# A change to a kernel

A Trainium2 kernel in Tile for eight cores. Each change is traced through the code before it is run; then its result is given, and at the end why.

## The inputs

From the reference program:

~~~python
kernel_name = 'mk_decoder_postln_d1_seqx_r4_1b0175'
~~~

The reference program's inputs, by name, type and shape, before any split over the cores:

~~~text
x: bfloat16 [8, 256, 512]
ctx_2048: bfloat16 [8, 256, 512]
L0_attn_w_qkv: bfloat16 [1536, 512]
L0_attn_w_proj: bfloat16 [512, 512]
L0_xattn_ssm_kernel: bfloat16 [32, 512]
L0_xattn_D: bfloat16 [32]
L0_ffn_router_w: bfloat16 [8, 512]
L0_ffn_wg: bfloat16 [8, 512, 352]
L0_ffn_wu: bfloat16 [8, 512, 352]
L0_ffn_wd: bfloat16 [8, 352, 512]
L0_ffn_sg: bfloat16 [512, 704]
L0_ffn_su: bfloat16 [512, 704]
L0_ffn_sd: bfloat16 [704, 512]
~~~

## The kernel

This version passes the check below.

~~~python
import ml_dtypes
import numpy as np
from concourse import bass, mybir
F32 = mybir.dt.float32
BF = mybir.dt.bfloat16
OP = mybir.AluOpType
AF = mybir.ActivationFunctionType
AX = mybir.AxisListType
MAGIC = 12582912.0
NEG = -1.0e30
ALL = ("core_a", "core_b", "hbm")
def input_shard_spec():
    return {
        "x": (ALL, None, None),
        "ctx_2048": (None, ALL, None),
        "L0_attn_w_qkv": (ALL, None),
        "L0_attn_w_proj": (ALL, None),
        "L0_xattn_ssm_kernel": (ALL, None),
        "L0_xattn_D": (ALL,),
    }
def _consts():
    ident = np.eye(128, dtype=np.float32)
    q = np.arange(128)
    m_nm = np.where(q[None, :] <= q[:, None], 0.0, NEG)
    maskz = np.concatenate([np.zeros((128, 128)), m_nm], 1)
    m_mn = m_nm.T
    sel = np.zeros((128, 4, 128))
    for g in range(4):
        for hq in range(4):
            sel[32 * g + hq, hq, :] = 1.0
    cls = np.zeros((128, 2))
    cls[:96, 0] = 1.0
    cls[96:, 1] = 1.0
    cbf = np.concatenate([ident, maskz, m_mn, sel.reshape(128, 512)], 1)
    gs = np.zeros((128, 3584))
    gs[8, :704] = 1.0
    for e in range(8):
        gs[e, 704 + 352 * e:704 + 352 * (e + 1)] = 1.0
    inv = np.array([1.0 / (1536 * 512), 1.0 / (512 * 512)])
    c32 = np.concatenate([cls, 0.5 * cls, np.tile(inv, (128, 1))], 1)
    return cbf.astype(ml_dtypes.bfloat16), gs.astype(ml_dtypes.bfloat16), c32.astype(np.float32)
def kernel(tc, ins, outs):
    nc = tc.nc
    x_d = ins["x"]
    ctx_d = ins["ctx_2048"]
    out_d = outs[0]
    V, S, T, G = nc.vector, nc.scalar, nc.tensor, nc.gpsimd
    cbf_np, gs_np, c32_np = _consts()
    cbf_d = nc.inline_tensor(cbf_np, name="cbf")
    gs_d = nc.inline_tensor(gs_np[0:9].copy(), name="gsel")
    c32_d = nc.inline_tensor(c32_np, name="c32")
    from contextlib import ExitStack
    with ExitStack() as es:
        sb = es.enter_context(tc.sbuf_pool(name="sb", bufs=1))
        wk = es.enter_context(tc.sbuf_pool(name="wk", bufs=2))
        dr = es.enter_context(tc.tile_pool(name="dr", bufs=1, space=bass.MemoryType.DRAM))
        sm = es.enter_context(tc.psum_pool(name="sm", bufs=4))
        _n = [0]
        def st(shape, dt, name):
            return sb.tile(shape, dt, name=name)
        def wt(shape, dt, tag, bufs=2):
            _n[0] += 1
            return wk.tile(shape, dt, name=f"{tag}_{_n[0]}", tag=tag, bufs=bufs)
        def ps(shape, dt=F32):
            _n[0] += 1
            return sm.tile(shape, dt, name=f"ps_{_n[0]}", tag="s")
        every1 = st([128, 8, 1], F32, "every1")
        early = tc.sbuf_pool(name="early", bufs=1)
        ea = early.__enter__()
        def et(shape, dt, name):
            return ea.tile(shape, dt, name=name)
        WQ = et([128, 4, 8, 192], BF, "WQ")
        WP = st([128, 4, 8, 64], BF, "WP")
        Z = st([128, 8, 1024], BF, "Z")
        ccx = tc.collective(replica_groups=[list(range(8))], sems=4,
                            shared_outs=[every1[:], WQ[:], WP[:], Z[:]])
        cc = ccx.__enter__()
        Wn = et([128, 2, 512], BF, "Wn")
        nc.sync.dma_start(out=Wn[0:96, :, :], in_=ins["L0_attn_w_qkv"].rearrange("(t p) f -> p t f", p=96))
        S.dma_start(out=Wn[96:128, :, :], in_=ins["L0_attn_w_proj"].rearrange("(t p) f -> p t f", p=32))
        kp = et([4, 640], BF, "kp")
        dd = et([4, 1], BF, "dd")
        V.memset(kp[:, 0:128], 0.0)
        nc.sync.dma_start(out=kp[:, 128:640], in_=ins["L0_xattn_ssm_kernel"][:, :])
        S.dma_start(out=dd[:], in_=ins["L0_xattn_D"].rearrange("(p o) -> p o", o=1))
        X = st([128, 2, 512], BF, "X")
        nc.sync.dma_start(out=X[:], in_=x_d[0, :, :].rearrange("(t p) f -> p t f", p=128))
        cb = st([128, 1024], BF, "cb")
        G.dma_start(out=cb[:], in_=cbf_d[:, :])
        c32 = st([128, 6], F32, "c32")
        G.dma_start(out=c32[:], in_=c32_d[:, :])
        ident = cb[:, 0:128]
        maskz = cb[:, 128:384]
        maskT = cb[:, 384:512]
        sel = cb[:, 512:1024].rearrange("p (a m) -> p a m", a=4)
        warm = st([128, 1], F32, "warm")
        V.memset(warm[:], 0.0)
        S.activation(warm[:], warm[:], AF.Exp)
        CT = et([128, 2, 512], BF, "CT")
        ctx_v = ctx_d.rearrange("(t b) r l -> t b r l", t=2)
        for t in range(2):
            S.dma_start(out=CT[:, t, :], in_=ctx_v[t].rearrange("b r l -> (b r) l"))
        rw = et([8, 512], BF, "rw")
        nc.sync.dma_start(out=rw[:], in_=ins["L0_ffn_router_w"][:, :])
        ones = st([128, 128], F32, "ones")
        V.memset(ones[:], 1.0)
        mhalf = st([128, 1], F32, "mhalf")
        G.memset(mhalf[:], -0.5)
        V.tensor_add(kp[:, 128:129], kp[:, 128:129], dd[:])
        scr = dr.tile([4, 640], BF, name="scr")
        nc.sync.dma_start(out=scr[:, :], in_=kp[:])
        TP = et([128, 4, 512], BF, "TP")
        base = scr[:, :]
        nc.sync.dma_start(out=TP[:], in_=bass.AP(base.tensor, base.offset + 1, [[1, 128], [640, 4], [1, 512]]))
        bulks = []
        def bulk(out, in_):
            i = nc.sync.dma_start(out=out, in_=in_)
            if len(bulks) >= 3:
                tc.add_manual_dep(i.ins, bulks[-3].ins.name,
                                  mybir.DependencyInfo(mybir.DependencyClass.Sync, mybir.DependencyReason.DATA),
                                  reason="pace bulk loads")
            bulks.append(i)
            return i
        pa = st([128, 2], F32, "pa")
        V.tensor_reduce(out=pa[:, 0:1], in_=Wn[:, 0, :], axis=AX.X, op=OP.add, apply_absolute_value=True)
        jnk = et([128, 512], BF, "jnk")
        S.activation(jnk[:], Wn[:, 1, :], AF.Abs, accum_out=pa[:, 1:2])
        WT = et([128, 4, 256], BF, "WT")
        wtp = ps([128, 4, 2, 128], BF)
        for c in range(4):
            for t in range(2):
                T.transpose(wtp[:, c, t, :], Wn[:, t, c * 128:(c + 1) * 128], ident)
        S.copy(WT[:, :, 0:192].rearrange("p c (t q) -> p c t q", t=2), wtp[:, :, :, 0:96])
        S.copy(WT[:, :, 192:256].rearrange("p c (t q) -> p c t q", t=2), wtp[:, :, :, 96:128])
        pb = st([128, 1], F32, "pb")
        V.tensor_add(pb[:], pa[:, 0:1], pa[:, 1:2])
        n1 = cc.remote_dma_broadcast_einops(every1[:], pb[:], remote_sem=cc.sems[0], repeat="R p f -> S p R f")
        cc.wait_inc(cc.sems[0], n1, acquire=[every1[:]], expected_ns=2500)
        tot = st([128, 1], F32, "tot")
        V.tensor_reduce(out=tot[:], in_=every1.rearrange("p r c -> p c r"), axis=AX.X, op=OP.add)
        P2 = st([128, 2], F32, "P2")
        V.tensor_scalar(P2[:], c32[:, 0:2], tot[:, 0:1], None, op0=OP.mult)
        pp = ps([128, 2])
        T.matmul(pp[:], lhsT=ones[:], rhs=P2[:], start=True, stop=True)
        mean = st([128, 2], F32, "mean")
        V.tensor_tensor(mean[:], pp[:], c32[:, 4:6], op=OP.mult)
        V.tensor_scalar(mean[:], mean[:], 1e-5, None, op0=OP.max)
        th2 = st([128, 4], F32, "th2")
        V.tensor_scalar(th2[:, 0:2], mean[:], 0.5, None, op0=OP.mult)
        V.tensor_scalar(th2[:, 2:4], mean[:], -0.5, None, op0=OP.mult)
        qsc = st([128, 1], F32, "qsc")
        V.tensor_scalar(qsc[:], mean[:, 0:1], mean[:, 0:1], 32.0 ** -0.5, op0=OP.mult, op1=OP.mult)
        am = st([128, 2], F32, "am")
        V.tensor_reduce(out=am[:], in_=X[:], axis=AX.X, op=OP.max, apply_absolute_value=True)
        V.tensor_scalar(am[:], am[:], 1e-5, 1.0 / 127.0, op0=OP.max, op1=OP.mult)
        ams = st([128, 2], F32, "ams")
        V.reciprocal(ams[:], am[:])
        XQ = et([128, 2, 512], BF, "XQ")
        for t in range(2):
            y = wt([128, 512], F32, "yq")
            S.activation(y[:], X[:, t, :], AF.Copy, bias=MAGIC, scale=ams[:, t:t + 1])
            V.tensor_scalar(XQ[:, t, :], y[:], MAGIC, am[:, t:t + 1], op0=OP.subtract, op1=OP.mult)
        XT = et([128, 4, 256], BF, "XT")
        xtp = ps([128, 4, 256], BF)
        for t in range(2):
            for c in range(4):
                T.transpose(xtp[:, c, t * 128:(t + 1) * 128], XQ[:, t, c * 128:(c + 1) * 128], ident)
        V.tensor_copy(XT[:], xtp[:])
        SQ = et([128, 4, 192], BF, "SQ")
        SP = et([128, 4, 64], BF, "SP")
        tl = et([128, 4, 192], BF, "tl")
        tl2 = et([128, 4, 64], BF, "tl2")
        for (dst, lo, w, k) in ((SQ, tl, WT[:, :, 0:192], 0), (SP, tl2, WT[:, :, 192:256], 1)):
            V.tensor_scalar(dst[:], w, th2[:, k:k + 1], None, op0=OP.is_gt)
            V.tensor_scalar(lo[:], w, th2[:, 2 + k:3 + k], None, op0=OP.is_lt)
            V.tensor_sub(dst[:], dst[:], lo[:])
        n2 = cc.remote_dma_broadcast_einops(WQ[:], SQ[:], remote_sem=cc.sems[1], repeat="R p c f -> S p c R f")
        cc.wait_inc(cc.sems[1], n2, acquire=[WQ[:]], expected_ns=7000)
        n3 = cc.remote_dma_broadcast_einops(WP[:], SP[:], remote_sem=cc.sems[2], repeat="R p c f -> S p c R f")
        cc.wait_inc(cc.sems[2], n3, acquire=[WP[:]], expected_ns=8000)
        WQf = WQ.rearrange("p c r f -> p c (r f)")
        WPf = WP.rearrange("p c r f -> p c (r f)")
        WG = st([128, 4, 3584], BF, "WG")
        WU = st([128, 4, 3584], BF, "WU")
        G.memset(WG[:, :, 3520:3584], 0.0)
        G.memset(WU[:, :, 3520:3584], 0.0)
        def gu(e):
            o = 704 + 352 * e
            bulk(WG[:, :, o:o + 352], ins["L0_ffn_wg"][e].rearrange("(c p) h -> p c h", p=128))
            bulk(WU[:, :, o:o + 352], ins["L0_ffn_wu"][e].rearrange("(c p) h -> p c h", p=128))
        for c in range(2):
            bulk(WG[:, 2 * c:2 * c + 2, 0:704], ins["L0_ffn_sg"][256 * c:256 * c + 256, :].rearrange("(c p) h -> p c h", p=128))
            bulk(WU[:, 2 * c:2 * c + 2, 0:704], ins["L0_ffn_su"][256 * c:256 * c + 256, :].rearrange("(c p) h -> p c h", p=128))
        for e in range(3):
            gu(e)
        cT = et([128, 4, 4, 8, 8], BF, "cT")
        CR = et([128, 2, 512], BF, "CR")
        for t in range(2):
            G.tensor_copy(CR[:, t].rearrange("p (m l) -> p m l", m=4), CT[:, t].rearrange("p (m l) -> p m l", m=4)[:, :, ::-1])
        for t in range(2):
            p = ps([128, 4, 4, 32], BF)
            for m in range(4):
                T.transpose(p[:, m].rearrange("p b r -> p (b r)"), CR[:, t, m * 128:(m + 1) * 128], ident)
            for m in range(4):
                V.tensor_copy(cT[:, m, :, :, 4 * t:4 * t + 4].rearrange("p h i b -> p (h i) b"), p[:, m].rearrange("p b r -> p r b"))
        ZS = et([128, 8, 4, 64, 4], BF, "ZS")
        for hh in range(4):
            _n[0] += 1
            KV = ea.tile([128, 4, 8, 8, 8], BF, name=f"KV{hh}", tag="KV", bufs=2)
            for m in range(4):
                c = cT[:, m, hh]
                V.tensor_tensor(KV[:, m], c[:, :, None, :].to_broadcast([128, 8, 8, 8]),
                                c[:, None, :, :].to_broadcast([128, 8, 8, 8]), op=OP.mult)
            for lt in range(4):
                p = ps([128, 64, 8])
                for m in range(lt + 1):
                    T.matmul(p.rearrange("p a b -> p (a b)"), lhsT=TP[:, hh, (lt - m) * 128:(lt - m + 1) * 128],
                             rhs=KV[:, m].rearrange("p j i b -> p (j i b)"), start=m == 0, stop=m == lt)
                S.copy(ZS[:, :, lt, :, hh].rearrange("p b a -> p a b"), p[:])
        n4 = cc.remote_dma_broadcast_einops(Z[:], ZS.rearrange("p b t a h -> p b (t a h)"),
                                            remote_sem=cc.sems[3], rearrange="R p S f -> S p R f")
        cc.wait_inc(cc.sems[3], n4, acquire=[Z[:]], expected_ns=9000)
        QK = st([128, 8, 256], BF, "QK")
        VV = st([128, 2, 16, 33], BF, "VV")
        G.memset(VV[:, :, :, 32:33], 1.0)
        for o2 in range(4):
            p = ps([128, 2, 256])
            for oo in range(2):
                o = 2 * o2 + oo
                for c in range(4):
                    T.matmul(p[:, oo, :], lhsT=WQf[:, c, o * 128:(o + 1) * 128], rhs=XT[:, c, :], start=c == 0, stop=c == 3)
            if o2 < 2:
                S.activation(QK[:, 2 * o2:2 * o2 + 2, :], p[:], AF.Copy, scale=qsc[:, 0:1])
            else:
                V.tensor_copy(QK[:, 2 * o2:2 * o2 + 2, :], p[:])
        for t in range(2):
            p = ps([128, 512])
            for c in range(4):
                T.matmul(p[:], lhsT=XT[:, c, t * 128:(t + 1) * 128], rhs=WQf[:, c, 1024:1536], start=c == 0, stop=c == 3)
            S.activation(VV[:, t, :, 0:32], p.rearrange("p (h d) -> p h d", d=32), AF.Copy, scale=mean[:, 0:1])
        NM = [st([128, 4, 32], BF, f"NM{t}") for t in range(2)]
        MT = [st([128, 128], BF, f"MT{t}") for t in range(2)]
        PT = {(t, m): st([128, 4, 4, 128], BF, f"PT{t}{m}") for t in range(2) for m in range(t + 1)}
        OQ = [None, None]
        osc = [st([128, 1], F32, f"osc{t}") for t in range(2)]
        for t in range(2):
            G.memset(NM[t][:], 0.0)
        with tc.psum_pool(name="big", bufs=2) as big:
            def pbig(shape):
                _n[0] += 1
                return big.tile(shape, F32, name=f"pb_{_n[0]}", tag="b")
            def qs(g, hq, t):
                return QK[32 * g:32 * g + 32, hq, t * 128:(t + 1) * 128]
            def ks(g, hq, m):
                return QK[32 * g:32 * g + 32, 4 + hq, m * 128:(m + 1) * 128]
            for t in range(2):
                ns = slice(t * 128, (t + 1) * 128)
                if t == 0:
                    for gp in range(2):
                        p = pbig([128, 2, 4, 128])
                        for gg in range(2):
                            T.matmul(p[:, gg], lhsT=ident, rhs=maskz[:, None, 128:256].to_broadcast([128, 4, 128]), start=True, stop=False, skip_group_check=True)
                        for hq in range(4):
                            for gg in range(2):
                                g = 2 * gp + gg
                                T.matmul(p[:, gg, hq, :], lhsT=qs(g, hq, 0), rhs=ks(g, hq, 0), start=False, stop=True, skip_group_check=True)
                        V.tensor_reduce(out=NM[0][:, 2 * gp:2 * gp + 2, 0:4], in_=p[:], axis=AX.X, op=OP.max, negate=True)
                else:
                    for g in range(4):
                        p = pbig([128, 4, 256])
                        for hb in range(2):
                            T.matmul(p[:, 2 * hb:2 * hb + 2, :], lhsT=ident, rhs=maskz[:, None, :].to_broadcast([128, 2, 256]), start=True, stop=False, skip_group_check=True)
                        for hq in range(4):
                            T.matmul(p[:, hq, :], lhsT=qs(g, hq, 1), rhs=QK[32 * g:32 * g + 32, 4 + hq, :], start=False, stop=True, skip_group_check=True)
                        V.tensor_reduce(out=NM[1][:, g, 0:4], in_=p[:], axis=AX.X, op=OP.max, negate=True)
                mtp = ps([128, 128], BF)
                T.transpose(mtp[:], NM[t].rearrange("p g r -> p (g r)"), ident)
                V.tensor_copy(MT[t][:], mtp[:])
                for m in range(t + 1):
                    for gp in range(2):
                        p = pbig([128, 2, 4, 128])
                        if m == t:
                            for gg in range(2):
                                T.matmul(p[:, gg], lhsT=ident, rhs=maskT[:, None, :].to_broadcast([128, 4, 128]), start=True, stop=False, skip_group_check=True)
                        for hq in range(4):
                            for gg in range(2):
                                g = 2 * gp + gg
                                T.matmul(p[:, gg, hq, :], lhsT=ks(g, hq, m), rhs=qs(g, hq, t), start=m != t, stop=False, skip_group_check=True)
                                T.matmul(p[:, gg, hq, :], lhsT=sel[32 * g:32 * g + 32, hq, :], rhs=MT[t][32 * g:32 * g + 32, :], start=False, stop=True, skip_group_check=True)
                        S.activation(PT[(t, m)][:, 2 * gp:2 * gp + 2], p[:], AF.Exp)
                po = pbig([128, 2, 512])
                for h in range(16):
                    o = po[:, h // 8, (h % 8) * 33:(h % 8) * 33 + 33]
                    for m in range(t + 1):
                        T.matmul(o, lhsT=PT[(t, m)][:, h % 4, h // 4, :], rhs=VV[:, m, h, :], start=m == 0, stop=m == t)
                pov = po[:, :, 0:264].rearrange("p b (k d) -> p b k d", d=33)
                rs = wt([128, 2, 8], F32, "rs")
                V.reciprocal(rs[:], pov[:, :, :, 32])
                oo = wt([128, 512], F32, "oo")
                V.tensor_tensor(oo.rearrange("p (b k d) -> p b k d", b=2, k=8), pov[:, :, :, 0:32],
                                rs[:, :, :, None].to_broadcast([128, 2, 8, 32]), op=OP.mult)
                om = wt([128, 1], F32, "om")
                V.tensor_reduce(out=om[:], in_=oo[:], axis=AX.X, op=OP.max, apply_absolute_value=True)
                V.tensor_scalar(om[:], om[:], 1e-5, 1.0 / 127.0, op0=OP.max, op1=OP.mult)
                os_ = wt([128, 1], F32, "os")
                V.reciprocal(os_[:], om[:])
                V.tensor_scalar(osc[t][:], om[:], mean[:, 1:2], None, op0=OP.mult)
                yo = wt([128, 512], F32, "yq")
                V.tensor_scalar(yo[:], oo[:], os_[:, 0:1], MAGIC, op0=OP.mult, op1=OP.add)
                oq = wt([128, 512], BF, "oq")
                V.tensor_scalar(oq[:], yo[:], MAGIC, None, op0=OP.subtract)
                OQ[t] = oq
        rwT = st([128, 4, 8], BF, "rwT")
        rp = ps([128, 4, 8], BF)
        for c in range(4):
            T.transpose(rp[:, c, :], rw[:, c * 128:(c + 1) * 128], ident[0:8, 0:8])
        V.tensor_copy(rwT[:], rp[:])
        ccx.__exit__(None, None, None)
        early.__exit__(None, None, None)
        late = es.enter_context(tc.sbuf_pool(name="late", bufs=1, reuse_waits="tile"))
        FO = [late.tile([128, 8, 512], BF, name=f"FO{t}") for t in range(2)]
        cc = es.enter_context(tc.collective(replica_groups=[list(range(8))], sems=2,
                                            shared_outs=[FO[0][:], FO[1][:]]))
        WD = late.tile([128, 28, 512], BF, name="WD")
        G.memset(WD[64:128, 27, :], 0.0)
        sd = ins["L0_ffn_sd"]
        wdf = ins["L0_ffn_wd"].rearrange("e h d -> (e h) d")
        bulk(WD[:, 0:3, :], sd[0:384, :].rearrange("(k p) d -> p k d", p=128))
        bulk(WD[:, 3:5, :], sd[384:640, :].rearrange("(k p) d -> p k d", p=128))
        bulk(WD[0:64, 5, :], sd[640:704, :])
        bulk(WD[64:128, 5, :], wdf[0:64, :])
        def down(a, b):
            bulk(WD[:, a:b, :], wdf[a * 128 - 704:b * 128 - 704, :].rearrange("(k p) d -> p k d", p=128))
        down(6, 9)
        down(9, 12)
        gu(3)
        down(12, 15)
        gu(4)
        down(15, 18)
        gu(5)
        down(18, 21)
        gu(6)
        down(21, 24)
        gu(7)
        down(24, 27)
        bulk(WD[0:64, 27, :], wdf[27 * 128 - 704:2816, :])
        GS = late.tile([128, 3584], BF, name="GS")
        G.memset(GS[:], 0.0)
        G.dma_start(out=GS[0:9, :], in_=gs_d[:, :])
        def layernorm(dst, src):
            s6 = wt([128, 6], F32, "s6")
            V.bn_stats(s6[:], src)
            mv = wt([128, 2], F32, "mv")
            V.bn_aggr(mv[:], s6[:])
            ve = wt([128, 1], F32, "ve")
            V.tensor_scalar(ve[:], mv[:, 1:2], 1e-5, None, op0=OP.add)
            rstd = wt([128, 1], F32, "rstd")
            G.tensor_tensor(rstd[:], ve[:], mhalf[:], op=OP.pow)
            V.tensor_scalar(dst, src, mv[:, 0:1], rstd[:, 0:1], op0=OP.subtract, op1=OP.mult)
        X2T, GT = [], []
        for t in range(2):
            otp = ps([128, 4, 128], BF)
            for c in range(4):
                T.transpose(otp[:, c, :], OQ[t][:, c * 128:(c + 1) * 128], ident)
            oT = wt([128, 4, 128], BF, "oT")
            S.copy(oT[:], otp[:])
            pr = ps([128, 512])
            for c in range(4):
                T.matmul(pr[:], lhsT=oT[:, c, :], rhs=WPf[:, c, :], start=c == 0, stop=c == 3)
            r1 = wt([128, 512], F32, "r1")
            V.scalar_tensor_tensor(r1[:], pr[:], osc[t][:, 0:1], X[:, t, :], op0=OP.mult, op1=OP.add)
            x1 = wt([128, 512], BF, "x1")
            layernorm(x1[:], r1[:])
            xp = ps([128, 4, 16, 8], BF)
            for c in range(4):
                T.transpose(xp[:, c].rearrange("p h i -> p (h i)"), x1[:, c * 128:(c + 1) * 128], ident)
            Q = wt([128, 4, 8, 16], BF, "Q")
            V.tensor_copy(Q[:, 0:2], xp[:, 0:2].rearrange("p l h i -> p l i h"))
            S.copy(Q[:, 2:4], xp[:, 2:4].rearrange("p l h i -> p l i h"))
            pd = wt([128, 4, 8, 8, 16], BF, "pd", bufs=1)
            for s in range(4):
                qv = Q[:, :, :, 4 * s:4 * s + 4].rearrange("p l i h -> p (l i) h")
                V.tensor_tensor(pd[:, :, :, :, 4 * s:4 * s + 4].rearrange("p l i j h -> p (l i) j h"),
                                Z[:, 4 * t + s, :].rearrange("p (a j h) -> p a j h", j=8, h=4),
                                qv[:, :, None, :].to_broadcast([128, 32, 8, 4]), op=OP.mult)
            r2 = ps([128, 512])
            for c in range(4):
                o = r2[:, c * 128:(c + 1) * 128]
                T.matmul(o, lhsT=Q[:, c].rearrange("p i h -> p (i h)"), rhs=ident, start=True, stop=False)
                for i in range(8):
                    T.matmul(o, lhsT=pd[:, c, i].rearrange("p j h -> p (j h)"), rhs=ident, start=False, stop=i == 7)
            x2 = wt([128, 512], BF, "x2")
            layernorm(x2[:], r2[:])
            yp = ps([128, 4, 8, 16], BF)
            for c in range(4):
                T.transpose(yp[:, c].rearrange("p j h -> p (j h)"), x2[:, c * 128:(c + 1) * 128], ident)
            x2T = wt([128, 4, 128], BF, "x2T")
            V.tensor_copy(x2T.rearrange("p c (h j) -> p c h j", j=8), yp.rearrange("p c j h -> p c h j"))
            X2T.append(x2T)
            pl = ps([128, 8])
            for c in range(4):
                T.matmul(pl[:], lhsT=x2T[:, c, :], rhs=rwT[:, c, :], start=c == 0, stop=c == 3)
            lg = wt([128, 8], F32, "lg")
            V.tensor_copy(lg[:], pl[:])
            top = wt([128, 8], F32, "top")
            V.max(top[:], lg[:])
            nmx = wt([128, 1], F32, "nmx")
            V.tensor_scalar(nmx[:], top[:, 0:1], -0.5, None, op0=OP.mult)
            th = wt([128, 8], F32, "th")
            S.activation(th[:], lg[:], AF.Tanh, bias=nmx[:, 0:1], scale=0.5)
            den = wt([128, 8], F32, "den")
            V.tensor_scalar(den[:], th[:], -1.0, 1.0, op0=OP.mult, op1=OP.add)
            V.reciprocal(den[:], den[:])
            ex = wt([128, 8], F32, "ex")
            z8 = wt([128, 2], F32, "z8")
            V.scalar_tensor_tensor(ex[:], th[:], 1.0, den[:], op0=OP.add, op1=OP.mult, accum_out=z8[:, 0:1])
            em = wt([128, 8], F32, "em")
            V.scalar_tensor_tensor(em[:], lg[:], top[:, 1:2], ex[:], op0=OP.is_ge, op1=OP.mult, accum_out=z8[:, 1:2])
            gd = wt([128, 1], F32, "gd")
            V.tensor_scalar(gd[:], z8[:, 0:1], 1e-20, z8[:, 1:2], op0=OP.mult, op1=OP.add)
            V.reciprocal(gd[:], gd[:])
            gm = st([128, 128], BF, f"gm{t}")
            G.memset(gm[:, 8:128], 0.0)
            G.memset(gm[:, 8:9], 1.0)
            V.tensor_scalar(gm[:, 0:8], em[:], gd[:, 0:1], None, op0=OP.mult)
            gp_ = ps([128, 128], BF)
            T.transpose(gp_[:], gm[:], ident)
            gT = wt([128, 128], BF, "gT")
            V.tensor_copy(gT[:], gp_[:])
            GT.append(gT)
        with tc.psum_pool(name="ff", bufs=2) as ff:
            for t in range(2):
                y = ps([128, 512])
                for c in range(4):
                    T.matmul(y[:, c * 128:(c + 1) * 128], lhsT=X2T[t][:, c, :], rhs=ident, start=c == 0, stop=False, skip_group_check=True)
                for k in range(7):
                    pg = ff.tile([128, 4, 128], F32, name=f"pg{t}{k}", tag="pg")
                    pu = ff.tile([128, 4, 128], F32, name=f"pu{t}{k}", tag="pu")
                    for (pt, w) in ((pg, WG), (pu, WU)):
                        for q in range(4):
                            ch = 4 * k + q
                            for c in range(4):
                                T.matmul(pt[:, q, :], lhsT=w[:, c, ch * 128:(ch + 1) * 128], rhs=X2T[t][:, c, :], start=c == 0, stop=c == 3)
                    sg = wt([128, 4, 128], BF, "sg", bufs=3)
                    S.activation(sg[:], pg[:], AF.Silu)
                    hh_ = wt([128, 4, 128], BF, "hh", bufs=3)
                    if k == 0:
                        V.tensor_tensor(hh_[:], sg[:], pu[:], op=OP.mult)
                    else:
                        gb = ps([128, 4, 128])
                        for q in range(4):
                            ch = 4 * k + q
                            T.matmul(gb[:, q, :], lhsT=GS[:, ch * 128:(ch + 1) * 128], rhs=GT[t][:], start=True, stop=True)
                        s2 = wt([128, 4, 128], BF, "s2", bufs=3)
                        V.tensor_tensor(s2[:], sg[:], gb[:], op=OP.mult)
                        V.tensor_tensor(hh_[:], s2[:], pu[:], op=OP.mult)
                    for q in range(4):
                        ch = 4 * k + q
                        T.matmul(y[:], lhsT=hh_[:, q, :], rhs=WD[:, ch, :], start=False, stop=ch == 27, skip_group_check=True)
                x3 = wt([128, 512], BF, "x3")
                layernorm(x3[:], y[:])
                n5 = cc.remote_dma_broadcast_einops(FO[t][:], x3[:], remote_sem=cc.sems[t], repeat="R p f -> S p R f")
                cc.wait_inc(cc.sems[t], n5, acquire=[FO[t][:]])
                nc.sync.dma_start(out=out_d[:, t * 128:(t + 1) * 128, :].rearrange("r p f -> p r f"), in_=FO[t][:])
~~~

## The check

Each version is built for the chip and then run in the instruction-level simulator with its race detector on. The run must end, and the outputs must be finite and agree with the reference within bounds. A version can fail by a data race, a semaphore race, a deadlock, NaN or inf, wrong values, a read of memory that it has not written, or a refusal by the build. The simulator fills memory that was never written with NaN and refuses most reads of bytes that still belong to an earlier tile. Tile gives a tile its slot at its first write; tiles of one tag take their slots in the order in which the code first writes them, while other ready work may be reordered; a deadlock over slots is found when the kernel is built. The race detector takes semaphore waits and drains, with what follows from them, as order. Queue order serves between TensorE's matmuls and transposes, except in the row-tile case below; on another engine it does not order a compute instruction's write after an earlier compute instruction's read, whatever the distance. It also counts as data races, when nothing orders them, two engines on one PSUM bank and 32-partition quadrant, reads included; two matmuls from different row tiles of one tiling mode into one bank and quadrant; and two Pool instructions in which different Q7 cores both read or both write the same 16 partitions, the cores being counted from each operand's start partition. A wait on an engine's compute instruction covers its earlier compute instructions. Most reads of SBUF or PSUM bytes last written under another tensor's name are refused, padding included.

## Change 1, to the kernel above

~~~diff
--- before.py
+++ after.py
@@ -78,15 +78,17 @@
         Wn = et([128, 2, 512], BF, "Wn")
         nc.sync.dma_start(out=Wn[0:96, :, :], in_=ins["L0_attn_w_qkv"].rearrange("(t p) f -> p t f", p=96))
         S.dma_start(out=Wn[96:128, :, :], in_=ins["L0_attn_w_proj"].rearrange("(t p) f -> p t f", p=32))
+        cb = st([128, 1024], BF, "cb")
+        nc.sync.dma_start(out=cb[:], in_=cbf_d[:, :])
+        CT = et([128, 2, 512], BF, "CT")
+        S.dma_start(out=CT[:], in_=ctx_d.rearrange("(t b) r l -> (b r) t l", t=2))
         kp = et([4, 640], BF, "kp")
         dd = et([4, 1], BF, "dd")
         V.memset(kp[:, 0:128], 0.0)
-        nc.sync.dma_start(out=kp[:, 128:640], in_=ins["L0_xattn_ssm_kernel"][:, :])
-        S.dma_start(out=dd[:], in_=ins["L0_xattn_D"].rearrange("(p o) -> p o", o=1))
         X = st([128, 2, 512], BF, "X")
         nc.sync.dma_start(out=X[:], in_=x_d[0, :, :].rearrange("(t p) f -> p t f", p=128))
-        cb = st([128, 1024], BF, "cb")
-        G.dma_start(out=cb[:], in_=cbf_d[:, :])
+        S.dma_start(out=kp[:, 128:640], in_=ins["L0_xattn_ssm_kernel"][:, :])
+        G.dma_start(out=dd[:], in_=ins["L0_xattn_D"].rearrange("(p o) -> p o", o=1))
         c32 = st([128, 6], F32, "c32")
         G.dma_start(out=c32[:], in_=c32_d[:, :])
         ident = cb[:, 0:128]
@@ -96,12 +98,8 @@
         warm = st([128, 1], F32, "warm")
         V.memset(warm[:], 0.0)
         S.activation(warm[:], warm[:], AF.Exp)
-        CT = et([128, 2, 512], BF, "CT")
-        ctx_v = ctx_d.rearrange("(t b) r l -> t b r l", t=2)
-        for t in range(2):
-            S.dma_start(out=CT[:, t, :], in_=ctx_v[t].rearrange("b r l -> (b r) l"))
         rw = et([8, 512], BF, "rw")
-        nc.sync.dma_start(out=rw[:], in_=ins["L0_ffn_router_w"][:, :])
+        G.dma_start(out=rw[:], in_=ins["L0_ffn_router_w"][:, :])
         ones = st([128, 128], F32, "ones")
         V.memset(ones[:], 1.0)
         mhalf = st([128, 1], F32, "mhalf")
@@ -134,6 +132,7 @@
         S.copy(WT[:, :, 192:256].rearrange("p c (t q) -> p c t q", t=2), wtp[:, :, :, 96:128])
         pb = st([128, 1], F32, "pb")
         V.tensor_add(pb[:], pa[:, 0:1], pa[:, 1:2])
+        CR = et([128, 2, 512], BF, "CR")
         n1 = cc.remote_dma_broadcast_einops(every1[:], pb[:], remote_sem=cc.sems[0], repeat="R p f -> S p R f")
         cc.wait_inc(cc.sems[0], n1, acquire=[every1[:]], expected_ns=2500)
         tot = st([128, 1], F32, "tot")
@@ -168,18 +167,24 @@
         V.tensor_copy(XT[:], xtp[:])
         SQ = et([128, 4, 192], BF, "SQ")
         SP = et([128, 4, 64], BF, "SP")
+        thi = et([128, 4, 192], BF, "thi")
+        thi2 = et([128, 4, 64], BF, "thi2")
         tl = et([128, 4, 192], BF, "tl")
         tl2 = et([128, 4, 64], BF, "tl2")
-        for (dst, lo, w, k) in ((SQ, tl, WT[:, :, 0:192], 0), (SP, tl2, WT[:, :, 192:256], 1)):
-            V.tensor_scalar(dst[:], w, th2[:, k:k + 1], None, op0=OP.is_gt)
+        for (dst, hi, lo, w, k) in ((SQ, thi, tl, WT[:, :, 0:192], 0), (SP, thi2, tl2, WT[:, :, 192:256], 1)):
+            V.tensor_scalar(hi[:], w, th2[:, k:k + 1], None, op0=OP.is_gt)
             V.tensor_scalar(lo[:], w, th2[:, 2 + k:3 + k], None, op0=OP.is_lt)
-            V.tensor_sub(dst[:], dst[:], lo[:])
+            V.tensor_tensor(dst[:], hi[:], lo[:], op=OP.subtract)
         n2 = cc.remote_dma_broadcast_einops(WQ[:], SQ[:], remote_sem=cc.sems[1], repeat="R p c f -> S p c R f")
         cc.wait_inc(cc.sems[1], n2, acquire=[WQ[:]], expected_ns=7000)
         n3 = cc.remote_dma_broadcast_einops(WP[:], SP[:], remote_sem=cc.sems[2], repeat="R p c f -> S p c R f")
         cc.wait_inc(cc.sems[2], n3, acquire=[WP[:]], expected_ns=8000)
         WQf = WQ.rearrange("p c r f -> p c (r f)")
         WPf = WP.rearrange("p c r f -> p c (r f)")
+        GS = st([128, 3584], BF, "GS")
+        for i in range(7):
+            G.memset(GS[:, 512 * i:512 * i + 512], 0.0)
+        G.dma_start(out=GS[0:9, :], in_=gs_d[:, :])
         WG = st([128, 4, 3584], BF, "WG")
         WU = st([128, 4, 3584], BF, "WU")
         G.memset(WG[:, :, 3520:3584], 0.0)
@@ -194,9 +199,8 @@
         for e in range(3):
             gu(e)
         cT = et([128, 4, 4, 8, 8], BF, "cT")
-        CR = et([128, 2, 512], BF, "CR")
-        for t in range(2):
-            G.tensor_copy(CR[:, t].rearrange("p (m l) -> p m l", m=4), CT[:, t].rearrange("p (m l) -> p m l", m=4)[:, :, ::-1])
+        for t in range(2):
+            V.tensor_copy(CR[:, t].rearrange("p (m l) -> p m l", m=4), CT[:, t].rearrange("p (m l) -> p m l", m=4)[:, :, ::-1])
         for t in range(2):
             p = ps([128, 4, 4, 32], BF)
             for m in range(4):
@@ -238,6 +242,50 @@
             for c in range(4):
                 T.matmul(p[:], lhsT=XT[:, c, t * 128:(t + 1) * 128], rhs=WQf[:, c, 1024:1536], start=c == 0, stop=c == 3)
             S.activation(VV[:, t, :, 0:32], p.rearrange("p (h d) -> p h d", d=32), AF.Copy, scale=mean[:, 0:1])
+        rwT = st([128, 4, 8], BF, "rwT")
+        rp = ps([128, 4, 8], BF)
+        for c in range(4):
+            T.transpose(rp[:, c, :], rw[:, c * 128:(c + 1) * 128], ident[0:8, 0:8])
+        V.tensor_copy(rwT[:], rp[:])
+        ccx.__exit__(None, None, None)
+        early.__exit__(None, None, None)
+        late = es.enter_context(tc.sbuf_pool(name="late", bufs=1, reuse_waits="tile"))
+        FO = [late.tile([128, 8, 512], BF, name=f"FO{t}") for t in range(2)]
+        cc = es.enter_context(tc.collective(replica_groups=[list(range(8))], sems=2,
+                                            shared_outs=[FO[0][:], FO[1][:]]))
+        WD = late.tile([128, 28, 512], BF, name="WD")
+        G.memset(WD[64:128, 27, :], 0.0)
+        sd = ins["L0_ffn_sd"]
+        wdf = ins["L0_ffn_wd"].rearrange("e h d -> (e h) d")
+        bulk(WD[:, 0:3, :], sd[0:384, :].rearrange("(k p) d -> p k d", p=128))
+        bulk(WD[:, 3:5, :], sd[384:640, :].rearrange("(k p) d -> p k d", p=128))
+        bulk(WD[0:64, 5, :], sd[640:704, :])
+        bulk(WD[64:128, 5, :], wdf[0:64, :])
+        def down(a, b):
+            bulk(WD[:, a:b, :], wdf[a * 128 - 704:b * 128 - 704, :].rearrange("(k p) d -> p k d", p=128))
+        down(6, 9)
+        down(9, 12)
+        gu(3)
+        down(12, 15)
+        gu(4)
+        down(15, 18)
+        gu(5)
+        down(18, 21)
+        gu(6)
+        down(21, 24)
+        gu(7)
+        down(24, 27)
+        bulk(WD[0:64, 27, :], wdf[27 * 128 - 704:2816, :])
+        def layernorm(dst, src):
+            s6 = wt([128, 6], F32, "s6")
+            V.bn_stats(s6[:], src)
+            mv = wt([128, 2], F32, "mv")
+            V.bn_aggr(mv[:], s6[:])
+            ve = wt([128, 1], F32, "ve")
+            V.tensor_scalar(ve[:], mv[:, 1:2], 1e-5, None, op0=OP.add)
+            rstd = wt([128, 1], F32, "rstd")
+            G.tensor_tensor(rstd[:], ve[:], mhalf[:], op=OP.pow)
+            V.tensor_scalar(dst, src, mv[:, 0:1], rstd[:, 0:1], op0=OP.subtract, op1=OP.mult)
         NM = [st([128, 4, 32], BF, f"NM{t}") for t in range(2)]
         MT = [st([128, 128], BF, f"MT{t}") for t in range(2)]
         PT = {(t, m): st([128, 4, 4, 128], BF, f"PT{t}{m}") for t in range(2) for m in range(t + 1)}
@@ -245,6 +293,78 @@
         osc = [st([128, 1], F32, f"osc{t}") for t in range(2)]
         for t in range(2):
             G.memset(NM[t][:], 0.0)
+        X2, X2T, GT = [], [], []
+        def chain(t):
+            otp = ps([128, 4, 128], BF)
+            for c in range(4):
+                T.transpose(otp[:, c, :], OQ[t][:, c * 128:(c + 1) * 128], ident)
+            oT = wt([128, 4, 128], BF, "oT")
+            S.copy(oT[:], otp[:])
+            pr = ps([128, 512])
+            for c in range(4):
+                T.matmul(pr[:], lhsT=oT[:, c, :], rhs=WPf[:, c, :], start=c == 0, stop=c == 3)
+            r1 = wt([128, 512], F32, "r1")
+            V.scalar_tensor_tensor(r1[:], pr[:], osc[t][:, 0:1], X[:, t, :], op0=OP.mult, op1=OP.add)
+            x1 = wt([128, 512], BF, "x1")
+            layernorm(x1[:], r1[:])
+            xp = ps([128, 4, 16, 8], BF)
+            for c in range(4):
+                T.transpose(xp[:, c].rearrange("p h i -> p (h i)"), x1[:, c * 128:(c + 1) * 128], ident)
+            Q = wt([128, 4, 8, 16], BF, "Q")
+            V.tensor_copy(Q[:, 0:2], xp[:, 0:2].rearrange("p l h i -> p l i h"))
+            S.copy(Q[:, 2:4], xp[:, 2:4].rearrange("p l h i -> p l i h"))
+            pd = wt([128, 4, 8, 8, 16], BF, "pd", bufs=1)
+            for s in range(4):
+                qv = Q[:, :, :, 4 * s:4 * s + 4].rearrange("p l i h -> p (l i) h")
+                V.tensor_tensor(pd[:, :, :, :, 4 * s:4 * s + 4].rearrange("p l i j h -> p (l i) j h"),
+                                Z[:, 4 * t + s, :].rearrange("p (a j h) -> p a j h", j=8, h=4),
+                                qv[:, :, None, :].to_broadcast([128, 32, 8, 4]), op=OP.mult)
+            r2 = ps([128, 512])
+            for c in range(4):
+                o = r2[:, c * 128:(c + 1) * 128]
+                T.matmul(o, lhsT=Q[:, c].rearrange("p i h -> p (i h)"), rhs=ident, start=True, stop=False)
+                for i in range(8):
+                    T.matmul(o, lhsT=pd[:, c, i].rearrange("p j h -> p (j h)"), rhs=ident, start=False, stop=i == 7)
+            x2 = wt([128, 512], BF, "x2")
+            layernorm(x2[:], r2[:])
+            yp = ps([128, 4, 8, 16], BF)
+            for c in range(4):
+                T.transpose(yp[:, c].rearrange("p j h -> p (j h)"), x2[:, c * 128:(c + 1) * 128], ident)
+            x2T = wt([128, 4, 128], BF, "x2T")
+            V.tensor_copy(x2T.rearrange("p c (h j) -> p c h j", j=8), yp.rearrange("p c j h -> p c h j"))
+            X2.append(x2)
+            X2T.append(x2T)
+            pl = ps([128, 8])
+            for c in range(4):
+                T.matmul(pl[:], lhsT=x2T[:, c, :], rhs=rwT[:, c, :], start=c == 0, stop=c == 3)
+            lg = wt([128, 8], F32, "lg")
+            V.tensor_copy(lg[:], pl[:])
+            top = wt([128, 8], F32, "top")
+            V.max(top[:], lg[:])
+            nmx = wt([128, 1], F32, "nmx")
+            V.tensor_scalar(nmx[:], top[:, 0:1], -0.5, None, op0=OP.mult)
+            th = wt([128, 8], F32, "th")
+            S.activation(th[:], lg[:], AF.Tanh, bias=nmx[:, 0:1], scale=0.5)
+            den = wt([128, 8], F32, "den")
+            V.tensor_scalar(den[:], th[:], -1.0, 1.0, op0=OP.mult, op1=OP.add)
+            V.reciprocal(den[:], den[:])
+            ex = wt([128, 8], F32, "ex")
+            z8 = wt([128, 2], F32, "z8")
+            V.scalar_tensor_tensor(ex[:], th[:], 1.0, den[:], op0=OP.add, op1=OP.mult, accum_out=z8[:, 0:1])
+            em = wt([128, 8], F32, "em")
+            V.scalar_tensor_tensor(em[:], lg[:], top[:, 1:2], ex[:], op0=OP.is_ge, op1=OP.mult, accum_out=z8[:, 1:2])
+            gd = wt([128, 1], F32, "gd")
+            V.tensor_scalar(gd[:], z8[:, 0:1], 1e-20, z8[:, 1:2], op0=OP.mult, op1=OP.add)
+            V.reciprocal(gd[:], gd[:])
+            gm = st([128, 128], BF, f"gm{t}")
+            G.memset(gm[:, 8:128], 0.0)
+            G.memset(gm[:, 8:9], 1.0)
+            V.tensor_scalar(gm[:, 0:8], em[:], gd[:, 0:1], None, op0=OP.mult)
+            gp_ = ps([128, 128], BF)
+            T.transpose(gp_[:], gm[:], ident)
+            gT = wt([128, 128], BF, "gT")
+            V.tensor_copy(gT[:], gp_[:])
+            GT.append(gT)
         with tc.psum_pool(name="big", bufs=2) as big:
             def pbig(shape):
                 _n[0] += 1
@@ -253,7 +373,7 @@
                 return QK[32 * g:32 * g + 32, hq, t * 128:(t + 1) * 128]
             def ks(g, hq, m):
                 return QK[32 * g:32 * g + 32, 4 + hq, m * 128:(m + 1) * 128]
-            for t in range(2):
+            def attention(t):
                 ns = slice(t * 128, (t + 1) * 128)
                 if t == 0:
                     for gp in range(2):
@@ -310,129 +430,13 @@
                 oq = wt([128, 512], BF, "oq")
                 V.tensor_scalar(oq[:], yo[:], MAGIC, None, op0=OP.subtract)
                 OQ[t] = oq
-        rwT = st([128, 4, 8], BF, "rwT")
-        rp = ps([128, 4, 8], BF)
-        for c in range(4):
-            T.transpose(rp[:, c, :], rw[:, c * 128:(c + 1) * 128], ident[0:8, 0:8])
-        V.tensor_copy(rwT[:], rp[:])
-        ccx.__exit__(None, None, None)
-        early.__exit__(None, None, None)
-        late = es.enter_context(tc.sbuf_pool(name="late", bufs=1, reuse_waits="tile"))
-        FO = [late.tile([128, 8, 512], BF, name=f"FO{t}") for t in range(2)]
-        cc = es.enter_context(tc.collective(replica_groups=[list(range(8))], sems=2,
-                                            shared_outs=[FO[0][:], FO[1][:]]))
-        WD = late.tile([128, 28, 512], BF, name="WD")
-        G.memset(WD[64:128, 27, :], 0.0)
-        sd = ins["L0_ffn_sd"]
-        wdf = ins["L0_ffn_wd"].rearrange("e h d -> (e h) d")
-        bulk(WD[:, 0:3, :], sd[0:384, :].rearrange("(k p) d -> p k d", p=128))
-        bulk(WD[:, 3:5, :], sd[384:640, :].rearrange("(k p) d -> p k d", p=128))
-        bulk(WD[0:64, 5, :], sd[640:704, :])
-        bulk(WD[64:128, 5, :], wdf[0:64, :])
-        def down(a, b):
-            bulk(WD[:, a:b, :], wdf[a * 128 - 704:b * 128 - 704, :].rearrange("(k p) d -> p k d", p=128))
-        down(6, 9)
-        down(9, 12)
-        gu(3)
-        down(12, 15)
-        gu(4)
-        down(15, 18)
-        gu(5)
-        down(18, 21)
-        gu(6)
-        down(21, 24)
-        gu(7)
-        down(24, 27)
-        bulk(WD[0:64, 27, :], wdf[27 * 128 - 704:2816, :])
-        GS = late.tile([128, 3584], BF, name="GS")
-        G.memset(GS[:], 0.0)
-        G.dma_start(out=GS[0:9, :], in_=gs_d[:, :])
-        def layernorm(dst, src):
-            s6 = wt([128, 6], F32, "s6")
-            V.bn_stats(s6[:], src)
-            mv = wt([128, 2], F32, "mv")
-            V.bn_aggr(mv[:], s6[:])
-            ve = wt([128, 1], F32, "ve")
-            V.tensor_scalar(ve[:], mv[:, 1:2], 1e-5, None, op0=OP.add)
-            rstd = wt([128, 1], F32, "rstd")
-            G.tensor_tensor(rstd[:], ve[:], mhalf[:], op=OP.pow)
-            V.tensor_scalar(dst, src, mv[:, 0:1], rstd[:, 0:1], op0=OP.subtract, op1=OP.mult)
-        X2T, GT = [], []
-        for t in range(2):
-            otp = ps([128, 4, 128], BF)
-            for c in range(4):
-                T.transpose(otp[:, c, :], OQ[t][:, c * 128:(c + 1) * 128], ident)
-            oT = wt([128, 4, 128], BF, "oT")
-            S.copy(oT[:], otp[:])
-            pr = ps([128, 512])
-            for c in range(4):
-                T.matmul(pr[:], lhsT=oT[:, c, :], rhs=WPf[:, c, :], start=c == 0, stop=c == 3)
-            r1 = wt([128, 512], F32, "r1")
-            V.scalar_tensor_tensor(r1[:], pr[:], osc[t][:, 0:1], X[:, t, :], op0=OP.mult, op1=OP.add)
-            x1 = wt([128, 512], BF, "x1")
-            layernorm(x1[:], r1[:])
-            xp = ps([128, 4, 16, 8], BF)
-            for c in range(4):
-                T.transpose(xp[:, c].rearrange("p h i -> p (h i)"), x1[:, c * 128:(c + 1) * 128], ident)
-            Q = wt([128, 4, 8, 16], BF, "Q")
-            V.tensor_copy(Q[:, 0:2], xp[:, 0:2].rearrange("p l h i -> p l i h"))
-            S.copy(Q[:, 2:4], xp[:, 2:4].rearrange("p l h i -> p l i h"))
-            pd = wt([128, 4, 8, 8, 16], BF, "pd", bufs=1)
-            for s in range(4):
-                qv = Q[:, :, :, 4 * s:4 * s + 4].rearrange("p l i h -> p (l i) h")
-                V.tensor_tensor(pd[:, :, :, :, 4 * s:4 * s + 4].rearrange("p l i j h -> p (l i) j h"),
-                                Z[:, 4 * t + s, :].rearrange("p (a j h) -> p a j h", j=8, h=4),
-                                qv[:, :, None, :].to_broadcast([128, 32, 8, 4]), op=OP.mult)
-            r2 = ps([128, 512])
-            for c in range(4):
-                o = r2[:, c * 128:(c + 1) * 128]
-                T.matmul(o, lhsT=Q[:, c].rearrange("p i h -> p (i h)"), rhs=ident, start=True, stop=False)
-                for i in range(8):
-                    T.matmul(o, lhsT=pd[:, c, i].rearrange("p j h -> p (j h)"), rhs=ident, start=False, stop=i == 7)
-            x2 = wt([128, 512], BF, "x2")
-            layernorm(x2[:], r2[:])
-            yp = ps([128, 4, 8, 16], BF)
-            for c in range(4):
-                T.transpose(yp[:, c].rearrange("p j h -> p (j h)"), x2[:, c * 128:(c + 1) * 128], ident)
-            x2T = wt([128, 4, 128], BF, "x2T")
-            V.tensor_copy(x2T.rearrange("p c (h j) -> p c h j", j=8), yp.rearrange("p c j h -> p c h j"))
-            X2T.append(x2T)
-            pl = ps([128, 8])
-            for c in range(4):
-                T.matmul(pl[:], lhsT=x2T[:, c, :], rhs=rwT[:, c, :], start=c == 0, stop=c == 3)
-            lg = wt([128, 8], F32, "lg")
-            V.tensor_copy(lg[:], pl[:])
-            top = wt([128, 8], F32, "top")
-            V.max(top[:], lg[:])
-            nmx = wt([128, 1], F32, "nmx")
-            V.tensor_scalar(nmx[:], top[:, 0:1], -0.5, None, op0=OP.mult)
-            th = wt([128, 8], F32, "th")
-            S.activation(th[:], lg[:], AF.Tanh, bias=nmx[:, 0:1], scale=0.5)
-            den = wt([128, 8], F32, "den")
-            V.tensor_scalar(den[:], th[:], -1.0, 1.0, op0=OP.mult, op1=OP.add)
-            V.reciprocal(den[:], den[:])
-            ex = wt([128, 8], F32, "ex")
-            z8 = wt([128, 2], F32, "z8")
-            V.scalar_tensor_tensor(ex[:], th[:], 1.0, den[:], op0=OP.add, op1=OP.mult, accum_out=z8[:, 0:1])
-            em = wt([128, 8], F32, "em")
-            V.scalar_tensor_tensor(em[:], lg[:], top[:, 1:2], ex[:], op0=OP.is_ge, op1=OP.mult, accum_out=z8[:, 1:2])
-            gd = wt([128, 1], F32, "gd")
-            V.tensor_scalar(gd[:], z8[:, 0:1], 1e-20, z8[:, 1:2], op0=OP.mult, op1=OP.add)
-            V.reciprocal(gd[:], gd[:])
-            gm = st([128, 128], BF, f"gm{t}")
-            G.memset(gm[:, 8:128], 0.0)
-            G.memset(gm[:, 8:9], 1.0)
-            V.tensor_scalar(gm[:, 0:8], em[:], gd[:, 0:1], None, op0=OP.mult)
-            gp_ = ps([128, 128], BF)
-            T.transpose(gp_[:], gm[:], ident)
-            gT = wt([128, 128], BF, "gT")
-            V.tensor_copy(gT[:], gp_[:])
-            GT.append(gT)
+            for t in range(2):
+                attention(t)
+                chain(t)
         with tc.psum_pool(name="ff", bufs=2) as ff:
             for t in range(2):
                 y = ps([128, 512])
-                for c in range(4):
-                    T.matmul(y[:, c * 128:(c + 1) * 128], lhsT=X2T[t][:, c, :], rhs=ident, start=c == 0, stop=False, skip_group_check=True)
+                T.matmul(y.rearrange("p (c h j) -> p c h j", c=4, h=16), lhsT=ident, rhs=X2[t].rearrange("p (c j h) -> p c h j", c=4, j=8), start=True, stop=False, skip_group_check=True)
                 for k in range(7):
                     pg = ff.tile([128, 4, 128], F32, name=f"pg{t}{k}", tag="pg")
                     pu = ff.tile([128, 4, 128], F32, name=f"pu{t}{k}", tag="pu")
~~~

### Trace

1. The diff, hunk by hunk.
- Loads: `cb` moves to the sync queue. `CT` becomes one DMA. `kp[:, 128:640]` moves to Scalar, and `dd` and `rw` to GpSimd.
- `CR` is created earlier, and its reversing copy moves from `G` to `V`.
- Ternary weights: new tiles `thi` (1536 B) and `thi2` (512 B) receive `is_gt`.
- `GS` leaves pool `late` for pool `sb`, with seven memsets of 512 columns and then its DMA.
- `rwT`, the collective exit, the `early` exit, `late`, `FO`, `WD`, the bulk loads and `layernorm` move ahead of attention.
- The post-attention block becomes `chain(t)`, the attention body becomes `attention(t)`, and they alternate. `X2` keeps each `x2`.
- In the FFN, four matmuls from `X2T` that seed `y` become one matmul with `lhsT=ident` and a permuted view of `X2[t]`.

2. Is the single `CT` load the same data? The old code has partition `(b r)` for each `t`, with `(t b)` of size 8. In the new view, the strides of `b` and `r` merge because `r` counts 32 rows of 512, so `(b r)` is 128 steps of 512. The middle index `t` steps 4*32*512. The destination is `[128, 2, 512]`. The same elements land in the same places.

3. Are `kp`, `dd` and `rw` written before they are read? `V.memset(kp[:, 0:128], 0.0)` covers the first columns and the Scalar DMA covers 128 to 639. `V.tensor_add(kp[:, 128:129], ..., dd[:])` reads tiles under their own names, so Tile puts waits on both DMAs. The transposes of `rw` likewise wait on its GpSimd DMA.

4. Ternary loop. First trip: `thi` gets `is_gt` over `[128, 4, 192]`, `tl` gets `is_lt`, and `SQ` gets their difference. Second and last trip: the same for `thi2`, `tl2` and `SP`, width 64. All operands start at partition 0, so both SBUF inputs share a quadrant. The values 1, 0 and -1 are exact in bf16.

5. `GS`: the seven memsets cover columns 0–511 through 3072–3583, which is all 3584. The DMA then overwrites rows 0 to 8 and must wait for those memsets through tile dependencies. The memsets write disjoint bytes. The later matmul reads every partition, and every partition is written.

6. Reversing copy on `V`: source and destination are SBUF bf16, one input, four groups of 128 with step -1 on the source. An element step along a partition may be negative, and partitions still come from dim 0. Each value of `t` fills 512 columns of `CR`, so both halves exist before the transposes.

7. Space. Growth in `sb` is 7168 B and in `early` 2048 B, while `late` shrinks from 52224 to 45056 B. Listed in full, `sb` now holds about 110176 B, `early` 64800 B and `wk` 45632 B. If every slot of all three pools is reserved at once, that is 220608 B, against about 212992 B (the Trainium skill's SBUF page gives about 208 KiB usable). The old figure on the same basis is 211392 B. However, `PT` (12288 B), `NM`, `MT` and `gm` are first written after `early` closes, as are most `wk` tags. Whether their bytes are held while `early` lives is not in the printed lines. In the later phase the sum is 110176 + 45056 + 45632 = 200864 B, which fits. A refusal is therefore possible but does not follow.

8. Can the earlier exit of `early` lose data? Of the tiles made before it, those read afterwards are `WP`, `Z`, `QK`, `VV`, `X`, `rwT`, `GS`, `WG`, `WU`, `cb`, `mean` and `mhalf`, all from `sb`. `WQ`, `XT`, `rw` and `ZS` have their last reads above the exit. `late` is opened with `reuse_waits="tile"`, so `FO` and `WD` wait on the old users of their bytes.

9. Slots of the alternation. `x2`, `x2T`, `gT` and `oq` have two slots each and two tiles each, so keeping `X2[0]` until the FFN needs no third slot. `pd` has one slot: the second trip waits for the first trip's matmuls, which do not depend on the second trip. PSUM: tag `s` has 4 banks, and `big` has 2 tiles of two banks, 8 in all. After `big` closes, `ff` takes 4 banks. In `chain`, `otp`, `pr`, `xp`, `r2`, `yp`, `pl` and `gp_` each end with an evacuation, so no cycle appears.

10. The new seed of `y`: is the operand legal? The output is 512 fp32, one bank. The moving view is `[128, 4, 16, 8]` in bf16 from SBUF, also 512 elements. `start=True` clears the bank's bits once, and later matmuls accumulate. One start in place of the old `start=c == 0` on the first of four columns leaves the same state.

11. Does it give the same numbers? The layout of `x2` decides. `xp` is the transpose of `x1`, so its partition is a feature and its free index is token `8h + i`. `Q` reorders tokens to `(i h)`. `T.matmul(o, lhsT=Q[:, c].rearrange("p i h -> p (i h)"), rhs=ident, ...)` puts `(i h)` on the output partitions and features on the columns. So partition `16i + h` of `r2` and `x2` holds token `8h + i`, with columns in plain feature order.

12. The old path undoes this on tokens: `x2T.rearrange("p c (h j) -> p c h j", j=8)` receives `yp.rearrange("p c j h -> p c h j")`. The free index of `x2T` is then the natural token, and the four old matmuls gave `y[token, 128c + f]`. For row 1 (h=0, j=1) that is `x2[16, 128c + f]`.

13. The new path uses `lhsT=ident`, so row p of `y` receives row p of `x2`. Row 1 receives `x2[1, ...]`, which is token 8. The rearrangement `"p (c j h) -> p c h j"` acts on the free axis: column `128c + 8h + j` receives feature `128c + 16j + h`. At c=0, column 1 receives feature 16. The permutation is applied to features instead of partitions. Row 0, column 0 agrees; row 1 agrees nowhere in token. In a middle row, p=64 (natural token 64, h=8, j=0) should receive `x2[8, f]` but receives `x2[64, ...]`, which is token 4.

14. Does anything later cancel it? The FFN terms accumulate through `hh_`, computed from `X2T` with natural tokens, so they sit on the right rows. The residual therefore joins the wrong token and feature, and `layernorm(x3[:], y[:])` normalizes the mixture. `FO[t]` and `out_d` carry it out unchanged. All values stay finite, and the residual is a normalized row of order one, so the error is far beyond rounding.

15. Weighing. The residual permutation is wrong on every schedule and reaches nearly every output element. The only thing that could come earlier is a space refusal, which rests on how slots are reserved. No unordered pair was found in the moved blocks. The forecast is finite but wrong values.

Verdict before the run: it gives wrong values (chance of passing: 3 in 100).

### Result

The version was refused by the build.

~~~text
ValueError: Not enough space for pool "early" with 63.28125 kb per partition, max_allocated=0 in MemoryType.SB. There was 55.6875 kb per partition left
Pool allocated at kernel.py:83
~~~

## Trying a fix

Pool `early` needs 63.28125 kb, 64800 B, and 55.6875 kb, 57024 B, are left beside `sb` and `wk`: 7776 B short. The build reserves each pool whole, which step 7 had left open, so `PT` counts although it is written after `early` closes. `GS` in `sb` (7168 B) and `thi` and `thi2` in `early` (2048 B) add 9216 B; without them 1440 B were free. A repair must free 7776 B while `early` is open. `late` opens after `early` closes and before `PT` is made, so `PT` (12288 B) belongs there; `GS` and `thi` stay. Behind the refusal stands step 13's wrong seed of `y`: the token permutation must be applied to partitions, by a permuted identity as `lhsT`, which keeps the single matmul.

~~~diff
--- before.py
+++ after.py
@@ -248,4 +248,6 @@
             T.transpose(rp[:, c, :], rw[:, c * 128:(c + 1) * 128], ident[0:8, 0:8])
         V.tensor_copy(rwT[:], rp[:])
+        pid = st([128, 128], BF, "pid")
+        V.tensor_copy(pid.rearrange("p (h j) -> p h j", j=8), ident.rearrange("p (j h) -> p h j", j=8))
         ccx.__exit__(None, None, None)
         early.__exit__(None, None, None)
@@ -289,5 +291,5 @@
         NM = [st([128, 4, 32], BF, f"NM{t}") for t in range(2)]
         MT = [st([128, 128], BF, f"MT{t}") for t in range(2)]
-        PT = {(t, m): st([128, 4, 4, 128], BF, f"PT{t}{m}") for t in range(2) for m in range(t + 1)}
+        PT = {(t, m): late.tile([128, 4, 4, 128], BF, name=f"PT{t}{m}") for t in range(2) for m in range(t + 1)}
         OQ = [None, None]
         osc = [st([128, 1], F32, f"osc{t}") for t in range(2)]
@@ -437,5 +439,5 @@
             for t in range(2):
                 y = ps([128, 512])
-                T.matmul(y.rearrange("p (c h j) -> p c h j", c=4, h=16), lhsT=ident, rhs=X2[t].rearrange("p (c j h) -> p c h j", c=4, j=8), start=True, stop=False, skip_group_check=True)
+                T.matmul(y[:], lhsT=pid[:], rhs=X2[t][:], start=True, stop=False, skip_group_check=True)
                 for k in range(7):
                     pg = ff.tile([128, 4, 128], F32, name=f"pg{t}{k}", tag="pg")
~~~

Moving `PT` frees 12288 B and `pid` takes 256, so 69056 B are left for 64800. Later `late` grows to 57344 B and the sum to about 201120 B, which fits. Column `8h + j` of `pid` has its one in partition `16j + h`, so `y` receives natural tokens and features, exactly. `PT` now waits for old users of `early` bytes, all issued before. The main risk is an unseen fault in the earlier collective or the alternation. Chance of passing: 80 in 100.

The patched version passed the check.

The run confirms that the patched version builds and passes; it was not run on a chip. The patch cures both faults and keeps `thi`, `thi2`, `GS` in `sb` and the single seed matmul. No run tested either hunk alone. It gives up 256 B for `pid` and the freedom of `PT` from waits on old users of its bytes. "must be applied to partitions, by a permuted identity" is too narrow: the kernel's four matmuls from `X2T` also seed `y` rightly.

## Why change 1 failed

A pool takes its whole size when it is opened, whatever its tiles' first writes. The figures show that rule: with every pool counted whole, the printed shapes fit them to within 160 bytes of the usable space on the Trainium skill's SBUF page. The patch bears it out, since the build accepted the pools once `PT`, written only after `early` closes, had left `sb`. With 1440 B free before the change, either addition, `GS` in `sb` or `thi` and `thi2` in `early`, was too large by itself. Before the change, `GS` was protected by lying in `late`, which takes over space that `early` has given back. The seed needs a second rule: a matmul's `lhsT` moves rows, while a rearranged `rhs` only moves columns.

On a chip. The build refuses this version, so no program exists and nothing reaches a chip.

The trace in hindsight. Step 7 went wrong in its conclusion, not its addition. It stopped at "Whether their bytes are held while `early` lives is not in the printed lines". It let late first writes stand as a way out, although `sb` and `wk` are entered on the `ExitStack` before `early.__enter__()` and are closed nowhere before it. A slot given at first write lies inside a pool and does not shrink the pool's reservation. The old total, 211392 B, already fitted on the full basis with little room. Step 15 then ranked the refusal as merely possible, below wrong values, though a build refusal precedes any run.

Steps 10 to 14 on the seed of `y` stand from the code, but that seed was never run. The patched version lacks the fault: column `8h + i` of `pid` picks row `16i + h` of `X2[t]`, so each token returns to its own row and the features keep their order.

To carry over. When a tile is added to a pool, or moves from a pool opened after another closes into one open throughout, add up all pools open together at full size, late-written tiles included. If that sum exceeds the limit, treat the build refusal as the first failure.
